# A change to a kernel

A Trainium2 kernel in Tile for eight cores. Each change is traced through the code before it is run; then its result is given, and at the end why.

## The inputs

From the reference program:

~~~python
kernel_name = 'mk_macaron_d1_jaxref_r4_be4fd2'
~~~

The reference program's inputs, by name, type and shape, before any split over the cores:

~~~text
L0_attn_x: bfloat16 [2, 4096, 256]
L0_attn_Wq: bfloat16 [256, 256]
L0_attn_Wk: bfloat16 [256, 256]
L0_attn_Wv: bfloat16 [256, 256]
L0_attn_Wb: bfloat16 [256, 4]
L0_attn_conv_q_w: bfloat16 [256, 1, 4]
L0_attn_conv_k_w: bfloat16 [256, 1, 4]
L0_attn_conv_v_w: bfloat16 [256, 1, 4]
L0_attn_rms_w: bfloat16 [64]
L0_attn_Wo: bfloat16 [256, 256]
L0_ffn_gate_w: bfloat16 [256, 8]
L0_ffn_w1: bfloat16 [8, 256, 128]
L0_ffn_w2: bfloat16 [8, 128, 256]
L0_ffn_w3: bfloat16 [8, 256, 128]
~~~

## The kernel

This version passes the check below. Lines that stand in the diff are not repeated here, as marked.

~~~python
import contextlib
import numpy as np
import ml_dtypes
import concourse.bass as bass
import concourse.tile as tile
from concourse import mybir
ACT = mybir.ActivationFunctionType
OP = mybir.AluOpType
AX = mybir.AxisListType
BF = mybir.dt.bfloat16
F32 = mybir.dt.float32
# ... lines 12 to 17 stand in the diff
    p = np.arange(128)[:, None]
    c = np.arange(128)[None, :]
    cols = {}
    parts = []
    off = 0
    def add(name, arr):
        nonlocal off
        cols[name] = (off, arr.shape[1])
        parts.append(arr.astype(np.float32))
        off += arr.shape[1]
    add("ident", (p == c))
    add("negident", -(p == c).astype(np.float32))
    add("upper", (p <= c))
    bd = ((p // 64) == (c // 64))
    add("bd", bd)
    add("negbd", -bd.astype(np.float32))
    c64 = np.arange(64)[None, :]
    for b in LEV:
        blk, e = c64 // b, c64 % b
        col = blk * 2 * b + e
        add("lev%d" % b, -((p // b % 2 == 1) & (p // (2 * b) == col // (2 * b))).astype(np.float32))
    add("ind", ((p // 64) == np.arange(2)[None, :]))
    add("i64", ((p % 64) == c64))
    add("eye16", np.tile(np.eye(16).reshape(1, 256), (128, 1)))
    return cols, np.concatenate(parts, axis=1).astype(ml_dtypes.bfloat16)
def even(ap, b):
    return ap.rearrange("p u (n two b) -> p u n two b", two=2, b=b)[:, :, :, 0, :]
def odd(ap, b):
    return ap.rearrange("p u (n two b) -> p u n two b", two=2, b=b)[:, :, :, 1, :]
def ev1(ap, b):
# ... lines 48 to 63 stand in the diff
def _kernel(tc, ins, out, st):
    nc = tc.nc
    cols, carr = _consts()
    cdram = nc.inline_tensor(carr, name="consts_tab")
    prm = np.zeros((8, 4), np.float32)
    for r in range(8):
        q = r % 4
        prm[r] = [float(q > 0), float(q > 0), float(q > 1), float(q > 2)]
    pdram = nc.inline_tensor(prm, name="core_tab")
    zdram = nc.inline_tensor(np.zeros((1, 4096), ml_dtypes.bfloat16), name="zero_tab")
    const = st.enter_context(tc.tile_pool(name="const", bufs=1))
    big = st.enter_context(tc.tile_pool(name="big", bufs=1))
    wk = st.enter_context(tc.tile_pool(name="wk", bufs=2))
    wk3 = st.enter_context(tc.tile_pool(name="wk3", bufs=3))
    ps = st.enter_context(tc.tile_pool(name="ps", bufs=3, space=bass.MemoryType.PSUM))
    psy = st.enter_context(tc.tile_pool(name="psy", bufs=2, space=bass.MemoryType.PSUM))
    dram = st.enter_context(tc.tile_pool(name="dram", bufs=1, space=bass.MemoryType.DRAM))
    attst = contextlib.ExitStack()
    att = attst.enter_context(tc.tile_pool(name="att", bufs=1))
    flip = [0]
    solo = [False]
    def psf(shape, dt=F32):
# ... lines 86 to 91 stand in the diff
    x_sb = big.tile([128, 8, 256], BF, name="x_sb")
    xv = ins["L0_attn_x"][0].rearrange("(i p) d -> p i d", p=128)
    C = const.tile([128, carr.shape[1]], BF, name="C")
    gate = const.tile([128, 2, 8], BF, name="gate")
    w1 = const.tile([128, 2, 8, 128], BF, name="w1")
    w3 = const.tile([128, 2, 8, 128], BF, name="w3")
    w2 = const.tile([128, 8, 256], BF, name="w2")
    wqkv = const.tile([128, 2, 3, 256], BF, name="wqkv")
    wb = const.tile([128, 2, 4], BF, name="wb")
    wo = const.tile([128, 2, 256], BF, name="wo")
# ... lines 102 to 116 stand in the diff
    for n, nm in enumerate(("q", "k", "v")):
        nc.sync.dma_start(out=cw[:, 2 * n:2 * n + 2, :], in_=ins["L0_attn_conv_%s_w" % nm].rearrange("(k p) o t -> p k (o t)", p=128))
    nc.sync.dma_start(out=wo[:], in_=ins["L0_attn_Wo"].rearrange("(k p) n -> p k n", p=128))
    rv = ins["L0_attn_rms_w"].rearrange("(p o) -> p o", o=1)
    nc.sync.dma_start(out=rw[0:64], in_=rv)
    nc.sync.dma_start(out=rw[64:128], in_=rv)
    pid = nc.gpsimd.partition_id()
    nc.gpsimd.dma_start(out=prmt[:], in_=pdram[bass.ds(pid, 1), :].to_broadcast([128, 4]))
    vpid = nc.vector.partition_id()
    def cst(name):
        o, n = cols[name]
        return C[:, o:o + n]
    ident = cst("ident")
    nhalf = const.tile([128, 16], F32, name="nhalf")
    nc.gpsimd.memset(nhalf[:], -0.5)
    diag = const.tile([128, 6, 4, 128], BF, name="diag")
    wos = const.tile([128, 2, 256], BF, name="wos")
    def gpow(ap, n, a=None):
        i1 = nhalf[:, 0:n]
        if a:
            i1 = i1.rearrange("p (a b) -> p a b", a=a)
        nc.gpsimd.tensor_tensor(out=ap, in0=ap, in1=i1, op=OP.pow)
    x1 = big.tile([128, 8, 256], F32, name="x1")
    qpt = big.tile([128, 8, 2, 128], BF, name="qpt")
    oloc = big.tile([128, 8, 256], BF, name="oloc")
    ssqe = big.tile([128, 8, 4], F32, name="ssqe")
# ... lines 143 to 152 stand in the diff
    Ua = att.tile([128, 8, 4, 128], BF, name="Ua")
    ktok = att.tile([128, 8, 256], BF, name="ktok")
# ... lines 155 to 165 stand in the diff
    nc.sync.dma_start(out=Ua[:].rearrange("p a b c -> p (a b c)"), in_=zrow)
    for t in ybuf.values():
        nc.sync.dma_start(out=t[:].rearrange("p a b -> p (a b)"), in_=zdram[0:1, 0:1024].to_broadcast([128, 1024]))
    def stats(src, t0, nt):
        mv = wk.tile([128, nt, 2], F32, name="mv")
        for i in range(nt):
            bst = wk3.tile([128, 6], F32, name="bst")
            nc.vector.bn_stats(out=bst[:], in_=src[:, t0 + i, :])
            nc.vector.bn_aggr(out=mv[:, i, :], in_=bst[:])
        rstd = wk.tile([128, nt], F32, name="rstd")
        nc.vector.tensor_scalar(out=rstd[:], in0=mv[:, :, 1], scalar1=EPS, scalar2=None, op0=OP.add)
        gpow(rstd[:], nt)
        return mv, rstd
    def norm_T(src, i, mv, rstd, j, dst, sl, pfn, lo=None):
        xn = wk3.tile([128, 256], BF, name="xn")
        nc.vector.tensor_scalar(out=xn[:], in0=src[:, i, :], scalar1=mv[:, j, 0:1], scalar2=rstd[:, j:j + 1], op0=OP.subtract, op1=OP.mult)
        pt = pfn([128, 2, 128], BF)
        for k in range(2):
            nc.tensor.transpose(pt[:, k, :], xn[:, k * 128:(k + 1) * 128], ident)
        nc.scalar.copy(out=dst[:, :, sl], in_=pt[:])
        if lo is not None:
            xf = wk3.tile([128, 256], F32, name="xf")
            nc.vector.tensor_scalar(out=xf[:], in0=src[:, i, :], scalar1=mv[:, j, 0:1], scalar2=rstd[:, j:j + 1], op0=OP.subtract, op1=OP.mult)
            xl = wk3.tile([128, 256], BF, name="xl")
            nc.gpsimd.tensor_tensor(out=xl[:], in0=xf[:], in1=xn[:], op=OP.subtract)
            pl = pfn([128, 2, 128], BF)
            for k in range(2):
                nc.tensor.transpose(pl[:, k, :], xl[:, k * 128:(k + 1) * 128], ident)
# ... lines 194 to 206 stand in the diff
            for a, xx in enumerate(parts):
                for k in range(2):
                    nc.tensor.matmul(lg[:, i, :], xx[:, k, i * 128:(i + 1) * 128], gate[:, k, :], start=(k == 0 and a == 0),
                                     stop=(k == 1 and a == len(parts) - 1))
        mx = wk.tile([128, nt, 8], F32, name="mx")
        for i in range(nt):
            nc.vector.max(out=mx[:, i, :], in_=lg[:, i, :])
        sh = [128, nt, 8]
        d = wk.tile(sh, F32, name="d")
        nc.vector.tensor_tensor(out=d[:], in0=lg[:], in1=mx[:, :, 0:1].to_broadcast(sh), op=OP.subtract)
        th = wk.tile(sh, F32, name="th")
# ... lines 218 to 224 stand in the diff
        ex = wk.tile(sh, F32, name="ex")
        nc.vector.scalar_tensor_tensor(out=ex[:], in0=th[:], scalar=1.0, in1=den[:], op0=OP.add, op1=OP.mult)
        z = wk.tile([128, nt], F32, name="z")
# ... lines 228 to 237 stand in the diff
        xsl, hl = {}, {}
        def s1(e):
            sb = psf([128, n])
            for i in range(nt):
                nc.tensor.matmul(sb[:, i * 128:(i + 1) * 128], s[:, i, e:e + 1].to_broadcast([128, 128]), ident, start=True, stop=True)
            sbs = wk.tile([128, 1, n], BF, name="sbs")
            nc.scalar.copy(out=sbs[:, 0, :], in_=sb[:])
            xs = wk.tile([128, 2, n], BF, name="xs")
            nc.vector.tensor_tensor(out=xs[:], in0=xT[:], in1=sbs[:].to_broadcast([128, 2, n]), op=OP.mult)
            xsl[e] = xs
        def s2(e):
            xs = xsl.pop(e)
            h1 = psf([128, n])
            h3 = psf([128, n])
            for w, hh in ((w1, h1), (w3, h3)):
                for k in range(2):
                    nc.tensor.matmul(hh[:], w[:, k, e, :], xs[:, k, :], start=(k == 0), stop=(k == 1))
            a = wk.tile([128, n], BF, name="a")
            nc.scalar.activation(out=a[:], in_=h1[:], func=ACT.Silu)
            h = wk3.tile([128, n], BF, name="h")
            nc.vector.tensor_tensor(out=h[:], in0=h3[:], in1=a[:], op=OP.mult)
            hl[e] = h
        def s3(e):
            h = hl.pop(e)
            for i in range(nt):
                nc.tensor.matmul(yb[i // 2][:, i % 2, :], h[:, i * 128:(i + 1) * 128], w2[:, e, :],
                                 start=(e == 0 and i % 2 == 0), stop=(e == 7), skip_group_check=True)
        s1(0)
        for e in range(9):
            if e + 1 < 8:
                s1(e + 1)
            if e < 8:
                s2(e)
            if e >= 1:
# ... lines 272 to 289 stand in the diff
        if j % 3 == 2:
# ... lines 291 to 420 stand in the diff
        Up = Ua[:, 2 * pi:2 * pi + 2].rearrange("p t h c -> p (t h) c")
        for b in LEV:
            nb = 64 // b
            y = ybuf[b, pi % 2]
            py = psa([128, 8, 64])
            for n, (t, h) in enumerate(tl):
# ... lines 427 to 433 stand in the diff
                for n, (t, h) in enumerate(tl):
                    nc.tensor.matmul(pT[:, n, :], Ua[:, t, h, :], ev1(y[:, n, :], b), start=False, stop=True, skip_group_check=True)
                nc.scalar.copy(out=even(Tp, b), in_=pT[:].rearrange("p u (n b) -> p u n b", b=b))
            pU = psa([128, 8, 64])
            if b == 32:
                nc.tensor.matmul(pU[:].rearrange("p u (n b) -> p u n b", b=b), ident, odd(Up, b), start=True, stop=False, skip_group_check=True)
            for n, (t, h) in enumerate(tl):
                nc.tensor.matmul(pU[:, n, :], y[:, n, :], od1(Ua[:, t, h, :], b), start=(b != 32), stop=True, skip_group_check=True)
            pv = pU[:].rearrange("p u (n b) -> p u n b", b=b)
            if b == 16:
                nc.vector.tensor_tensor(out=odd(Up, b), in0=pv, in1=odd(Up, b), op=OP.add)
            elif b == 32:
# ... lines 446 to 452 stand in the diff
        nc.gpsimd.memset(X[0][:], 0.0)
        for pr in range(2):
            nc.gpsimd.tensor_copy(out=X[0][:, pr, 0:128], in_=ident)
    def wu(pi):
        for t in (2 * pi, 2 * pi + 1):
            pw = psa([128, 4, 128])
# ... lines 459 to 465 stand in the diff
            t, pr = 2 * pi + n // 2, n % 2
# ... lines 467 to 473 stand in the diff
            start_chain()
        Xo = X[0]
        Xs[t] = Xo
        px = psa([128, 2, 256])
        Xn = att.tile([128, 2, 256], BF, name="Xc%d" % t)
        for pr in range(2):
            nc.tensor.matmul(px[:, pr, :], MTa[:, t, pr, :], Xo[:, pr, :], start=True, stop=False, skip_group_check=True)
            nc.tensor.matmul(px[:, pr, 128:256], ktok[:, t, pr * 128:(pr + 1) * 128], WUa[:, t, 1, pr * 128:(pr + 1) * 128], start=False, stop=True, skip_group_check=True)
        nc.scalar.copy(out=Xn[:, :, 0:128], in_=px[:, :, 0:128])
        nc.vector.tensor_tensor(out=Xn[:, :, 128:256], in0=px[:, :, 128:256], in1=cst("bd").unsqueeze(1).to_broadcast([128, 2, 128]), op=OP.mult)
        X[0] = Xn
    def qe(pi):
        pq = psa([128, 2, 2, 128])
        for t in (0, 1):
# ... lines 488 to 532 stand in the diff
        if e == 0:
            nc.vector.tensor_copy(out=cwf[:], in_=cw[:])
            nc.vector.tensor_copy(out=rwf[:], in_=rw[:])
        if 1 <= e <= 8:
            for n in range(3 * (e - 1), 3 * e):
# ... lines 538 to 553 stand in the diff
    for pr in range(2):
# ... lines 555 to 572 stand in the diff
        nc.gpsimd.memset(sbd[:], 0.0)
        cc.wait_inc(recv, inc, acquire=[sall[:]])
    ssel = big.tile([128, 3, 2, 2, 64], BF, name="ssel")
    nc.vector.tensor_copy(out=ssel[:].rearrange("p j a b c -> p j (a b c)"), in_=sall[:, bass.ds((vpid // 4) * 4, 3), :])
    for j in range(3):
        for h in range(2):
            hs = slice(64 * h, 64 * h + 64)
            if j:
                nc.vector.scalar_tensor_tensor(out=ptb[hs, j, :, 64 * h:64 * h + 64], in0=ssel[hs, j, :, 0, :], scalar=prmt[hs, 1 + j:2 + j],
                                               in1=iw[hs, j, :].unsqueeze(1).to_broadcast([64, 2, 64]), op0=OP.mult, op1=OP.add)
            nc.vector.tensor_scalar(out=sbd[hs, j, :, 64 * h:64 * h + 64], in0=ssel[hs, j, :, 1, :], scalar1=prmt[hs, 1 + j:2 + j], scalar2=None, op0=OP.mult)
    S0 = sbd[:, 0]
    for j in (1, 2):
        pz = psa([128, 2, 128])
        for pr in range(2):
            nc.tensor.matmul(pz[:, pr, :], ptb[:, j, pr, :], S0[:, pr, :], start=True, stop=True)
        Sn = wk.tile([128, 2, 128], BF, name="Sn")
        nc.vector.tensor_tensor(out=Sn[:], in0=pz[:], in1=sbd[:, j], op=OP.add)
        S0 = Sn
# ... lines 592 to 600 stand in the diff
            for a in range(m):
# ... lines 602 to 608 stand in the diff
            osq = op_.tile([128, 2, 256], F32, name="osq", bufs=2)
            nc.scalar.activation(out=osq[:, 0:m], in_=o[:, i:i + m], func=ACT.Square)
# ... lines 611 to 617 stand in the diff
            nc.vector.tensor_tensor(out=on[:].rearrange("p (h d) -> p h d", h=4), in0=o[:, i, :].rearrange("p (h d) -> p h d", h=4),
                                    in1=ms[:, i, :].unsqueeze(2).to_broadcast([128, 4, 64]), op=OP.mult)
            pt2 = psa([128, 2, 128], BF)
            for k in range(2):
                nc.tensor.transpose(pt2[:, k, :], on[:, k * 128:(k + 1) * 128], ident)
            oT = op_.tile([128, 2, 128], BF, name="oT", bufs=3)
            nc.scalar.copy(out=oT[:], in_=pt2[:])
            pwo = psa([128, 256])
# ... lines 626 to 644 stand in the diff
~~~

## The check

Each version is built for the chip and then run in the instruction-level simulator with its race detector on. The run must end, and the outputs must be finite and agree with the reference within bounds. A version can fail by a data race, a semaphore race, a deadlock, NaN or inf, wrong values, a read of memory that it has not written, or a refusal by the build. The simulator fills memory that was never written with NaN and refuses most reads of bytes that still belong to an earlier tile. Tile gives a tile its slot at its first write; tiles of one tag take their slots in the order in which the code first writes them, while other ready work may be reordered; a deadlock over slots is found when the kernel is built.

## Change 1, to the kernel above

~~~diff
--- before.py
+++ after.py
@@ -12,6 +12,7 @@
 GROUPS = [list(range(8))]
 EPS = 1e-5
 LEV = (16, 32, 64)
+BL = ((0, 3), (3, 3), (6, 2))
 def input_shard_spec():
     return {"L0_attn_x": ("core_a", ("core_b", "hbm"), None)}
 def _consts():
@@ -48,16 +49,6 @@
     return ap.rearrange("p (n two b) -> p n two b", two=2, b=b)[:, :, 0, :]
 def od1(ap, b):
     return ap.rearrange("p (n two b) -> p n two b", two=2, b=b)[:, :, 1, :]
-def run(*streams):
-    live = [list(x) if isinstance(x, tuple) else [x, 1] for x in streams]
-    while live:
-        for it in list(live):
-            for _ in range(it[1]):
-                try:
-                    next(it[0])
-                except StopIteration:
-                    live.remove(it)
-                    break
 def kernel(tc, ins, outs):
     with contextlib.ExitStack() as st:
         _kernel(tc, ins, outs[0], st)
@@ -86,6 +77,8 @@
         return ps.tile(shape, dt, tag="f", name="mmf")
     def psa(shape, dt=F32):
         flip[0] += 1
+        if solo[0] and flip[0] % 8 < 2:
+            return psy.tile(shape, dt, tag="y", name="y")
         if solo[0] and flip[0] % 2:
             return ps.tile(shape, dt, tag="f", name="mmf")
         return ps.tile(shape, dt, tag="a", name="mma")
@@ -102,15 +95,15 @@
     cw = const.tile([128, 6, 4], BF, name="cw")
     rw = const.tile([128, 1], BF, name="rw")
     prmt = const.tile([128, 4], F32, name="prmt")
-    nc.sync.dma_start(out=x_sb[:, 7:8, :], in_=xv[:, 7:8, :])
+    nc.sync.dma_start(out=x_sb[:, 1:4, :], in_=xv[:, 0:3, :])
+    nc.scalar.dma_start(out=x_sb[:, 0:1, :], in_=xv[:, 7:8, :])
     nc.scalar.dma_start(out=C[:], in_=cdram[:, :])
     nc.sync.dma_start(out=gate[:], in_=ins["L0_ffn_gate_w"].rearrange("(k p) e -> p k e", p=128))
-    nc.sync.dma_start(out=x_sb[:, 0:4, :], in_=xv[:, 0:4, :])
+    nc.sync.dma_start(out=x_sb[:, 4:8, :], in_=xv[:, 3:7, :])
     for k in range(2):
         nc.scalar.dma_start(out=w1[:, k], in_=ins["L0_ffn_w1"][:, k * 128:(k + 1) * 128, :].rearrange("e p h -> p e h"))
         nc.sync.dma_start(out=w3[:, k], in_=ins["L0_ffn_w3"][:, k * 128:(k + 1) * 128, :].rearrange("e p h -> p e h"))
     nc.sync.dma_start(out=w2[:], in_=ins["L0_ffn_w2"].rearrange("e h d -> h e d"))
-    nc.sync.dma_start(out=x_sb[:, 4:7, :], in_=xv[:, 4:7, :])
     for n, nm in enumerate(("Wq", "Wk", "Wv")):
         nc.sync.dma_start(out=wqkv[:, :, n, :], in_=ins["L0_attn_" + nm].rearrange("(k p) n -> p k n", p=128))
     nc.sync.dma_start(out=wb[:], in_=ins["L0_attn_Wb"].rearrange("(k p) n -> p k n", p=128))
@@ -143,10 +136,9 @@
     xnT = att.tile([128, 2, 1024], BF, name="xnT")
     u = att.tile([128, 6, 1027], BF, name="u")
     kT = att.tile([128, 2, 1024], BF, name="kT")
-    vT = att.tile([128, 2, 512], BF, name="vT")
     qT = att.tile([128, 2, 1024], BF, name="qT")
-    qbd = att.tile([128, 2, 2, 512], BF, name="qbd")
-    kbd = att.tile([128, 4, 2, 2, 128], BF, name="kbd")
+    qbd = att.tile([128, 2, 2, 384], BF, name="qbd")
+    kbd = att.tile([128, 3, 2, 2, 128], BF, name="kbd")
     ATa = att.tile([128, 8, 4, 128], BF, name="ATa")
     AQa = att.tile([128, 8, 4, 128], BF, name="AQa")
     Ta = att.tile([128, 8, 4, 128], BF, name="Ta")
@@ -155,11 +147,10 @@
     kvb = att.tile([128, 8, 2, 256], BF, name="kvb")
     WUa = att.tile([128, 8, 2, 256], BF, name="WUa")
     MTa = att.tile([128, 8, 2, 128], BF, name="MTa")
-    QeTa = att.tile([128, 8, 2, 128], BF, name="QeTa")
     cbv = att.tile([128, 8, 2, 4], F32, name="cbv")
     ybuf = {(b, n): att.tile([128, 8, 128], BF, name="ybuf%d_%d" % (b, n)) for b in LEV for n in range(2)}
     zrow = zdram[0:1, :].to_broadcast([128, 4096])
-    zhalf = zdram[0:1, 0:2048].to_broadcast([128, 2048])
+    zhalf = zdram[0:1, 0:1536].to_broadcast([128, 1536])
     nc.sync.dma_start(out=qbd[:].rearrange("p a b c -> p (a b c)"), in_=zhalf)
     nc.sync.dma_start(out=kbd[:].rearrange("p i a b c -> p (i a b c)"), in_=zhalf)
     nc.sync.dma_start(out=Ta[:].rearrange("p a b c -> p (a b c)"), in_=zrow)
@@ -194,13 +185,11 @@
             nc.scalar.copy(out=lo[:, :, sl], in_=pl[:])
     def gating(src, t0, nt, exact):
         n = nt * 128
-        xT = wk.tile([128, 2, n], BF, name="xT")
+        xT = wk3.tile([128, 2, n], BF, name="xT")
         xL = att.tile([128, 2, n], BF, name="xL") if exact else None
         mv, rstd = stats(src, t0, nt)
-        yield
         for i in range(nt):
             norm_T(src, t0 + i, mv, rstd, i, xT, slice(i * 128, i * 128 + 128), psf, xL)
-            yield
         lg = psf([128, nt, 8])
         parts = (xT, xL) if exact else (xT,)
         for i in range(nt):
@@ -218,7 +207,6 @@
         nc.scalar.activation(out=th[:], in_=d[:], func=ACT.Tanh, scale=0.5)
         sel = wk.tile(sh, F32, name="sel")
         nc.vector.tensor_tensor(out=sel[:], in0=lg[:], in1=mx[:, :, 1:2].to_broadcast(sh), op=OP.is_ge)
-        yield
         den = wk.tile(sh, F32, name="den")
         nc.vector.tensor_scalar(out=den[:], in0=th[:], scalar1=-1.0, scalar2=1.0, op0=OP.mult, op1=OP.add)
         nc.vector.reciprocal(out=den[:], in_=den[:])
@@ -228,10 +216,10 @@
         nc.vector.tensor_reduce(out=z[:], in_=ex[:], axis=AX.X, op=OP.add)
         nc.vector.reciprocal(out=z[:], in_=z[:])
         nc.vector.tensor_tensor(out=ex[:], in0=ex[:], in1=sel[:], op=OP.mult)
-        s = wk.tile(sh, BF, name="s")
+        s = wk3.tile(sh, BF, name="s")
         nc.vector.tensor_tensor(out=s[:], in0=ex[:], in1=z[:].unsqueeze(2).to_broadcast(sh), op=OP.mult)
-        yield (xT, s)
-    def experts(src, t0, nt, dst, xT, s, extra=None):
+        return xT, s
+    def experts(src, t0, nt, dst, xT, s, rot=0, extra=None):
         n = nt * 128
         ny = (nt + 1) // 2
         yb = [psy.tile([128, 2, 256], F32, tag="y", name="y") for _ in range(ny)]
@@ -272,18 +260,13 @@
                 s3(e - 1)
             if extra:
                 extra(e)
-            yield
         for j in range(ny):
             m = min(2, nt - 2 * j)
-            nc.vector.scalar_tensor_tensor(out=dst[:, t0 + 2 * j:t0 + 2 * j + m, :], in0=yb[j][:, 0:m, :], scalar=0.5,
-                                           in1=src[:, t0 + 2 * j:t0 + 2 * j + m, :], op0=OP.mult, op1=OP.add)
-        yield
-    def ffn(src, t0, nt, dst, exact, extra=None):
-        r = None
-        for r in gating(src, t0, nt, exact):
-            yield
-        yield from experts(src, t0, nt, dst, r[0], r[1], extra)
-    def proj_j(g, j, lo, hi):
+            d0 = (t0 + 2 * j - rot) % 8
+            for a, n in ((0, m),) if d0 + m <= 8 else ((0, 1), (1, 1)):
+                nc.vector.scalar_tensor_tensor(out=dst[:, (d0 + a) % 8:(d0 + a) % 8 + n, :], in0=yb[j][:, a:a + n, :], scalar=0.5,
+                                               in1=src[:, t0 + 2 * j + a:t0 + 2 * j + a + n, :], op0=OP.mult, op1=OP.add)
+    def proj(j, lo, hi):
         p = psa([128, hi - lo])
         for k in range(2):
             nc.tensor.matmul(p[:], wqkv[:, k, j // 2, (j % 2) * 128:(j % 2) * 128 + 128], xnT[:, k, lo:hi], start=(k == 0), stop=(k == 1))
@@ -291,130 +274,129 @@
             nc.vector.tensor_copy(out=u[:, j, 3 + lo:3 + hi], in_=p[:])
         else:
             nc.scalar.copy(out=u[:, j, 3 + lo:3 + hi], in_=p[:])
+    def conv(j, lo, hi, dst):
+        p = psa([128, hi - lo])
+        for t in range(4):
+            nc.tensor.matmul(p[:], diag[:, j, t, :], u[:, j, lo + t:hi + t], start=(t == 0), stop=(t == 3))
+        nc.scalar.activation(out=dst, in_=p[:], func=ACT.Silu)
     def lnT(t0, nt):
         mv, rstd = stats(x1, t0, nt)
-        yield
         for i in range(nt):
             norm_T(x1, t0 + i, mv, rstd, i, xnT, slice((t0 + i) * 128, (t0 + i + 1) * 128), psa)
-            yield
     hmine = big.tile([128, 6, 3], BF, name="hmine")
     hall = big.tile([128, 8, 18], BF, name="hall")
     def halo():
-        yield from lnT(7, 1)
+        lnT(7, 1)
         p = psa([128, 6, 3])
         for j in range(6):
             for k in range(2):
                 nc.tensor.matmul(p[:, j, :], wqkv[:, k, j // 2, (j % 2) * 128:(j % 2) * 128 + 128], xnT[:, k, 1021:1024], start=(k == 0), stop=(k == 1))
         nc.vector.tensor_copy(out=hmine[:], in_=p[:])
-        yield
         with tc.collective(replica_groups=GROUPS, shared_outs=[hall[:]], sems=1) as cc:
             (recv,) = cc.sems
             inc = cc.remote_dma_broadcast_einops(hall[:], hmine[:].rearrange("p a b -> p (a b)"), remote_sem=recv, repeat="R p f -> S p R f")
             cc.wait_inc(recv, inc, acquire=[hall[:]])
-        yield
     def halo_in():
         nc.vector.tensor_scalar(out=u[:, :, 0:3].unsqueeze(1), in0=hall[:, bass.ds((vpid + 7) % 8, 1), :].rearrange("p o (a b) -> p o a b", a=6),
                                 scalar1=prmt[:, 0:1], scalar2=None, op0=OP.mult)
-    def prep(g):
-        base = 512 * g
-        cs = slice(base, base + 512)
-        yield from lnT(4 * g, 4 - g)
-        for j in range(6):
-            proj_j(g, j, base, base + 512)
-            yield
-        if g == 0:
+    def kv(b):
+        t0, nt = BL[b]
+        lo, hi = t0 * 128, (t0 + nt) * 128
+        n = hi - lo
+        for j in (2, 3, 4, 5):
+            proj(j, lo, hi)
+        if b == 0:
             halo_in()
-        dstt = (qT, qT, kT, kT, vT, vT)
-        sq = att.tile([128, 4, 512], BF, name="sq")
-        for j in (2, 3, 0, 1, 4, 5):
-            p = psa([128, 512])
-            for t in range(4):
-                nc.tensor.matmul(p[:], diag[:, j, t, :], u[:, j, base + t:base + t + 512], start=(t == 0), stop=(t == 3))
-            nc.scalar.activation(out=dstt[j][:, j % 2, cs if j < 4 else slice(0, 512)], in_=p[:], func=ACT.Silu)
-            if j == 3:
-                nc.gpsimd.tensor_tensor(out=sq[:, 2:4, :], in0=kT[:, :, cs], in1=kT[:, :, cs], op=OP.mult)
-            if j == 1:
-                for h in range(2):
-                    nc.gpsimd.tensor_copy(out=qbd[64 * h:64 * h + 64, :, h, :], in_=qT[64 * h:64 * h + 64, :, cs])
-                nc.gpsimd.tensor_tensor(out=sq[:, 0:2, :], in0=qT[:, :, cs], in1=qT[:, :, cs], op=OP.mult)
-            yield
-        ts = slice(4 * g, 4 * g + 4)
-        pss = psa([128, 4, 8])
-        for i in range(4):
+        vT = att.tile([128, 2, n], BF, name="vT", bufs=2)
+        sq = att.tile([128, 2, n], BF, name="sqk")
+        for j in (2, 3):
+            conv(j, lo, hi, kT[:, j - 2, lo:hi])
+        nc.gpsimd.tensor_tensor(out=sq[:], in0=kT[:, :, lo:hi], in1=kT[:, :, lo:hi], op=OP.mult)
+        for j in (4, 5):
+            conv(j, lo, hi, vT[:, j - 4, :])
+        ts = slice(t0, t0 + nt)
+        pss = psa([128, nt, 8])
+        for i in range(nt):
+            for k in range(2):
+                nc.tensor.matmul(pss[:, i, 4:8], xnT[:, k, lo + i * 128:lo + (i + 1) * 128], wb[:, k, :], start=(k == 0), stop=(k == 1))
             for c in range(2):
-                nc.tensor.matmul(pss[:, i, 2 * c:2 * c + 2], sq[:, 2 + c, i * 128:(i + 1) * 128], cst("ind"), start=True, stop=True)
-            for k in range(2):
-                nc.tensor.matmul(pss[:, i, 4:8], xnT[:, k, base + i * 128:base + (i + 1) * 128], wb[:, k, :], start=(k == 0), stop=(k == 1))
-        bt = wk.tile([128, 4, 4], F32, name="bt")
+                nc.tensor.matmul(pss[:, i, 2 * c:2 * c + 2], sq[:, c, i * 128:(i + 1) * 128], cst("ind"), start=True, stop=True)
+        bt = wk.tile([128, nt, 4], F32, name="bt")
         nc.scalar.activation(out=bt[:], in_=pss[:, :, 4:8], func=ACT.Tanh, scale=0.5)
-        rk = wk.tile([128, 4, 4], F32, name="rk")
+        rk = wk.tile([128, nt, 4], F32, name="rk")
         nc.vector.tensor_copy(out=rk[:], in_=pss[:, :, 0:4])
-        gpow(rk[:], 16, 4)
+        gpow(rk[:], 4 * nt, nt)
         nc.vector.tensor_scalar(out=bt[:], in0=bt[:], scalar1=0.5, scalar2=0.5, op0=OP.mult, op1=OP.add)
         nc.vector.tensor_tensor(out=cbv[:, ts, 1, :], in0=bt[:], in1=rk[:], op=OP.mult)
         nc.vector.tensor_tensor(out=cbv[:, ts, 0, :], in0=cbv[:, ts, 1, :], in1=rk[:], op=OP.mult)
-        yield
-        for i in range(4 * g, 4 * g + 4):
+        for i in range(t0, t0 + nt):
             tk = slice(i * 128, (i + 1) * 128)
             pt = psa([128, 2, 256], BF)
             for k in range(2):
                 nc.tensor.transpose(pt[:, 0, k * 128:(k + 1) * 128], kT[:, k, tk], ident)
-                nc.tensor.transpose(pt[:, 1, k * 128:(k + 1) * 128], vT[:, k, (i % 4) * 128:(i % 4 + 1) * 128], ident)
+                nc.tensor.transpose(pt[:, 1, k * 128:(k + 1) * 128], vT[:, k, (i - t0) * 128:(i - t0 + 1) * 128], ident)
             nc.scalar.copy(out=ktok[:, i, :], in_=pt[:, 0, :])
             nc.vector.tensor_tensor(out=kvb[:, i].rearrange("p n (h d) -> p (n h) d", h=4), in0=pt[:].rearrange("p n (h d) -> p (n h) d", h=4),
                                     in1=cbv[:, i].rearrange("p n h -> p (n h)").unsqueeze(2).to_broadcast([128, 8, 64]), op=OP.mult)
-            yield
             pk = psa([128, 2, 128], BF)
             for k in range(2):
                 nc.tensor.transpose(pk[:, k, :], kvb[:, i, 0, k * 128:(k + 1) * 128], ident)
-            nc.scalar.copy(out=kbd[0:64, i % 4, :, 0, :], in_=pk[0:64])
-            nc.vector.tensor_copy(out=kbd[64:128, i % 4, :, 1, :], in_=pk[64:128])
-            yield
+            nc.scalar.copy(out=kbd[0:64, i - t0, :, 0, :], in_=pk[0:64])
+            nc.vector.tensor_copy(out=kbd[64:128, i - t0, :, 1, :], in_=pk[64:128])
             pa = psa([128, 4, 128])
             for pr in range(2):
-                nc.tensor.matmul(pa[:, 2 * pr:2 * pr + 2, :], kT[:, pr, tk], kbd[:, i % 4, pr], start=True, stop=True)
+                nc.tensor.matmul(pa[:, 2 * pr:2 * pr + 2, :], kT[:, pr, tk], kbd[:, i - t0, pr], start=True, stop=True)
             nc.scalar.copy(out=ATa[:, i], in_=pa[:])
-            yield
-        d1 = dram.tile([128, 256], BF, name="d1_%d" % g)
+    def inv(b, eng):
+        t0, nt = BL[b]
+        np_ = nt * 32
+        d1 = dram.tile([np_, 256], BF, name="d1_%d" % b)
         d1v = d1[:].rearrange("(u k) (e c) -> k e u c", k=8, e=16)
         for k in range(8):
             ks = slice(16 * k, 16 * k + 16)
-            nc.sync.dma_start(out=d1v[k], in_=ATa[ks, 4 * g:4 * g + 4, :, ks].rearrange("e t h c -> e (t h) c"))
-        BT = att.tile([128, 16, 16], BF, name="BT")
+            nc.sync.dma_start(out=d1v[k], in_=ATa[ks, t0:t0 + nt, :, ks].rearrange("e t h c -> e (t h) c"))
+        BT = att.tile([np_, 16, 16], BF, name="BT%d" % (b % 2))
         nc.sync.dma_start(out=BT[:].rearrange("p e c -> p (e c)"), in_=d1[:])
-        yield
-        for i in range(4 * g, 4 * g + 4):
-            tk = slice(i * 128, (i + 1) * 128)
-            pb = psa([128, 4, 128])
-            for pr in range(2):
-                nc.tensor.matmul(pb[:, 2 * pr:2 * pr + 2, :], kT[:, pr, tk], qbd[:, pr, :, (i % 4) * 128:(i % 4 + 1) * 128], start=True, stop=True)
-            nc.vector.tensor_tensor(out=AQa[:, i], in0=pb[:], in1=cst("upper").unsqueeze(1).to_broadcast([128, 4, 128]), op=OP.mult)
-            yield
-        psq = psa([128, 4, 4])
-        for i in range(4):
-            for c in range(2):
-                nc.tensor.matmul(psq[:, i, 2 * c:2 * c + 2], sq[:, c, i * 128:(i + 1) * 128], cst("ind"), start=True, stop=True)
-        nc.vector.tensor_scalar(out=ssqe[:, ts, :], in0=psq[:], scalar1=64.0 * EPS, scalar2=None, op0=OP.mult)
-        yield
-        Tm = att.tile([128, 16, 16], F32, name="Tm")
-        nc.gpsimd.tensor_copy(out=Tm[:].rearrange("p a b -> p (a b)"), in_=cst("eye16"))
-        tmp = att.tile([128, 16, 16], F32, name="tmpm")
+        Tm = att.tile([np_, 16, 16], F32, name="Tm%d" % (b % 2))
+        nc.gpsimd.tensor_copy(out=Tm[:].rearrange("p a b -> p (a b)"), in_=cst("eye16")[0:np_])
+        tmp = att.tile([np_, 16, 16], F32, name="tmpm%d" % (b % 2))
         for j in range(15):
-            sh = [128, 15 - j, j + 1]
-            nc.gpsimd.tensor_tensor(out=tmp[:, j + 1:16, 0:j + 1], in0=BT[:, j, j + 1:16].unsqueeze(2).to_broadcast(sh),
-                                    in1=Tm[:, j, 0:j + 1].unsqueeze(1).to_broadcast(sh), op=OP.mult)
-            nc.gpsimd.tensor_tensor(out=Tm[:, j + 1:16, 0:j + 1], in0=Tm[:, j + 1:16, 0:j + 1], in1=tmp[:, j + 1:16, 0:j + 1], op=OP.subtract)
-        TU = att.tile([128, 2, 16, 16], BF, name="TU")
-        nc.gpsimd.tensor_copy(out=TU[:, 0], in_=Tm[:])
-        nc.gpsimd.tensor_copy(out=TU[:, 1], in_=Tm[:].rearrange("p a b -> p b a"))
-        d2 = dram.tile([128, 2, 256], BF, name="d2_%d" % g)
+            sh = [np_, 15 - j, j + 1]
+            eng.tensor_tensor(out=tmp[:, j + 1:16, 0:j + 1], in0=BT[:, j, j + 1:16].unsqueeze(2).to_broadcast(sh),
+                              in1=Tm[:, j, 0:j + 1].unsqueeze(1).to_broadcast(sh), op=OP.mult)
+            eng.tensor_tensor(out=Tm[:, j + 1:16, 0:j + 1], in0=Tm[:, j + 1:16, 0:j + 1], in1=tmp[:, j + 1:16, 0:j + 1], op=OP.subtract)
+        TU = att.tile([np_, 2, 16, 16], BF, name="TU%d" % (b % 2))
+        eng.tensor_copy(out=TU[:, 0], in_=Tm[:])
+        eng.tensor_copy(out=TU[:, 1], in_=Tm[:].rearrange("p a b -> p b a"))
+        d2 = dram.tile([np_, 2, 256], BF, name="d2_%d" % b)
         nc.sync.dma_start(out=d2[:], in_=TU[:].rearrange("p w a b -> p w (a b)"))
         d2v = d2[:].rearrange("(u k) w (r c) -> w k r u c", k=8, r=16)
         for k in range(8):
             ks = slice(16 * k, 16 * k + 16)
             for w, dst in ((0, Ta), (1, Ua)):
-                nc.sync.dma_start(out=dst[ks, 4 * g:4 * g + 4, :, ks].rearrange("e t h c -> e (t h) c"), in_=d2v[w, k])
-        yield
+                nc.sync.dma_start(out=dst[ks, t0:t0 + nt, :, ks].rearrange("e t h c -> e (t h) c"), in_=d2v[w, k])
+    def qpath(b):
+        t0, nt = BL[b]
+        lo, hi = t0 * 128, (t0 + nt) * 128
+        n = hi - lo
+        for j in (0, 1):
+            proj(j, lo, hi)
+        sq = att.tile([128, 2, n], BF, name="sqq")
+        for j in (0, 1):
+            conv(j, lo, hi, qT[:, j, lo:hi])
+        for h in range(2):
+            nc.gpsimd.tensor_copy(out=qbd[64 * h:64 * h + 64, :, h, 0:n], in_=qT[64 * h:64 * h + 64, :, lo:hi])
+        nc.gpsimd.tensor_tensor(out=sq[:], in0=qT[:, :, lo:hi], in1=qT[:, :, lo:hi], op=OP.mult)
+        for i in range(t0, t0 + nt):
+            pb = psa([128, 4, 128])
+            for pr in range(2):
+                nc.tensor.matmul(pb[:, 2 * pr:2 * pr + 2, :], kT[:, pr, i * 128:(i + 1) * 128], qbd[:, pr, :, (i - t0) * 128:(i - t0 + 1) * 128], start=True, stop=True)
+            nc.vector.tensor_tensor(out=AQa[:, i], in0=pb[:], in1=cst("upper").unsqueeze(1).to_broadcast([128, 4, 128]), op=OP.mult)
+        psq = psa([128, nt, 4])
+        for i in range(nt):
+            for c in range(2):
+                nc.tensor.matmul(psq[:, i, 2 * c:2 * c + 2], sq[:, c, i * 128:(i + 1) * 128], cst("ind"), start=True, stop=True)
+        nc.vector.tensor_scalar(out=ssqe[:, t0:t0 + nt, :], in0=psq[:], scalar1=64.0 * EPS, scalar2=None, op0=OP.mult)
     def levels(pi):
         tl = [(t, h) for t in (2 * pi, 2 * pi + 1) for h in range(4)]
         Tp = Ta[:, 2 * pi:2 * pi + 2].rearrange("p t h c -> p (t h) c")
@@ -427,7 +409,6 @@
                 nc.tensor.matmul(py[:, n, :], ATa[:, t, h, :], ev1(Ta[:, t, h, :], b), start=True, stop=True)
             nc.vector.tensor_tensor(out=even(y[:], b), in0=py[:].rearrange("p u (n b) -> p u n b", b=b),
                                     in1=cst("lev%d" % b).rearrange("p (n b) -> p n b", b=b).unsqueeze(1).to_broadcast([128, 8, nb, b]), op=OP.mult)
-            yield
             if b < 64:
                 pT = psa([128, 8, 64])
                 nc.tensor.matmul(pT[:].rearrange("p u (n b) -> p u n b", b=b), ident, even(Tp, b), start=True, stop=False, skip_group_check=True)
@@ -446,7 +427,6 @@
                 nc.scalar.copy(out=odd(Up, b), in_=pv)
             else:
                 nc.scalar.copy(out=Up[0:64, :, 64:128], in_=pU[0:64])
-            yield
     X = [None]
     def start_chain():
         X[0] = wk.tile([128, 2, 256], BF, name="X")
@@ -459,7 +439,6 @@
             for h in range(4):
                 nc.tensor.matmul(pw[:, h, :], Ua[:, t, h, :], kvb[:, t, :, h * 64:(h + 1) * 64], start=True, stop=True)
             nc.scalar.copy(out=WUa[:, t].rearrange("p w (h d) -> p h w d", h=4), in_=pw[:].rearrange("p h (w d) -> p h w d", w=2))
-            yield
         pm = psa([128, 4, 128])
         nc.tensor.matmul(pm[:], ident, cst("negident").unsqueeze(1).to_broadcast([128, 4, 128]), start=True, stop=False, skip_group_check=True)
         for n in range(4):
@@ -467,7 +446,6 @@
             nc.tensor.matmul(pm[:, n, :], WUa[:, t, 0, pr * 128:(pr + 1) * 128], ktok[:, t, pr * 128:(pr + 1) * 128], start=False, stop=True, skip_group_check=True)
         nc.vector.tensor_tensor(out=MTa[:, 2 * pi:2 * pi + 2].rearrange("p t a b -> p (t a) b"), in0=pm[:],
                                 in1=cst("negbd").unsqueeze(1).to_broadcast([128, 4, 128]), op=OP.mult)
-        yield
     Xs = {}
     def chain(t):
         if X[0] is None:
@@ -488,45 +466,26 @@
             for hh in range(4):
                 h = hh % 2
                 nc.tensor.matmul(pq[64 * h:64 * h + 64, t, hh // 2, :], WUa[:, 2 * pi + t, 0, hh * 64:(hh + 1) * 64], AQa[:, 2 * pi + t, hh, :], start=True, stop=True)
-        nc.vector.tensor_tensor(out=QeTa[:, 2 * pi:2 * pi + 2], in0=qT[:, :, 256 * pi:256 * pi + 256].rearrange("p a (t c) -> p t a c", t=2),
+        q = att.tile([128, 2, 2, 128], BF, name="QeT", bufs=2)
+        nc.vector.tensor_tensor(out=q[:], in0=qT[:, :, 256 * pi:256 * pi + 256].rearrange("p a (t c) -> p t a c", t=2),
                                 in1=pq[:], op=OP.subtract)
-        yield
-    def outs_(pi):
+        return q
+    def outs_(pi, QeT):
         pp = psa([128, 2, 2, 128])
         po = psa([128, 2, 256])
         for n in range(2):
             t = 2 * pi + n
             for pr in range(2):
-                nc.tensor.matmul(pp[:, n, pr, :], Xs[t][:, pr, 0:128], QeTa[:, t, pr, :], start=True, stop=True)
+                nc.tensor.matmul(pp[:, n, pr, :], Xs[t][:, pr, 0:128], QeT[:, n, pr, :], start=True, stop=True)
         for n in range(2):
             t = 2 * pi + n
             for pr in range(2):
-                nc.tensor.matmul(po[:, n, pr * 128:(pr + 1) * 128], QeTa[:, t, pr, :], Xs[t][:, pr, 128:256], start=True, stop=False, skip_group_check=True)
+                nc.tensor.matmul(po[:, n, pr * 128:(pr + 1) * 128], QeT[:, n, pr, :], Xs[t][:, pr, 128:256], start=True, stop=False, skip_group_check=True)
                 for h in range(2):
                     hh = 2 * pr + h
                     nc.tensor.matmul(po[:, n, hh * 64:(hh + 1) * 64], AQa[:, t, hh, :], WUa[:, t, 1, hh * 64:(hh + 1) * 64], start=False, stop=True, skip_group_check=True)
         nc.scalar.copy(out=qpt[:, 2 * pi:2 * pi + 2], in_=pp[:])
         nc.vector.tensor_copy(out=oloc[:, 2 * pi:2 * pi + 2, :], in_=po[:])
-        yield
-    def lv(g):
-        a, b = levels(2 * g), levels(2 * g + 1)
-        for _ in range(6):
-            next(a, None)
-            next(b, None)
-            yield
-        next(a, None)
-        next(b, None)
-    def post(g):
-        for pi in (2 * g, 2 * g + 1):
-            yield from wu(pi)
-            for t in (2 * pi, 2 * pi + 1):
-                chain(t)
-                yield
-    def late(g):
-        for pi in (2 * g, 2 * g + 1):
-            yield from qe(pi)
-        for pi in (2 * g, 2 * g + 1):
-            yield from outs_(pi)
     cwf = const.tile([128, 6, 4], F32, name="cwf")
     rwf = const.tile([128, 1], F32, name="rwf")
     def weights_prep(e):
@@ -538,16 +497,40 @@
                 nc.vector.tensor_scalar(out=diag[:, n // 4, n % 4, :], in0=ident, scalar1=cwf[:, n // 4, n % 4:n % 4 + 1], scalar2=None, op0=OP.mult)
         if e == 8:
             nc.vector.tensor_scalar(out=wos[:], in0=wo[:], scalar1=rwf[:], scalar2=None, op0=OP.mult)
-    run(ffn(x_sb, 7, 1, x1, True))
-    run(ffn(x_sb, 0, 4, x1, True, weights_prep), halo())
-    run(ffn(x_sb, 4, 3, x1, True), (prep(0), 3))
+    ga = gating(x_sb, 0, 4, True)
+    gb = gating(x_sb, 4, 4, True)
+    experts(x_sb, 0, 4, x1, *ga, rot=1, extra=weights_prep)
+    halo()
+    experts(x_sb, 4, 4, x1, *gb, rot=1)
+    lnT(0, 3)
+    kv(0)
+    inv(0, nc.gpsimd)
     solo[0] = True
-    run(prep(1), lv(0))
-    def first():
-        yield from post(0)
-        yield from late(0)
-    run(lv(1), first())
-    run(post(1))
+    lnT(3, 4)
+    kv(1)
+    inv(1, nc.gpsimd)
+    kv(2)
+    inv(2, nc.vector)
+    levels(0)
+    wu(0)
+    chain(0)
+    chain(1)
+    levels(1)
+    levels(2)
+    levels(3)
+    wu(1)
+    chain(2)
+    chain(3)
+    wu(2)
+    chain(4)
+    chain(5)
+    wu(3)
+    chain(6)
+    chain(7)
+    for b in range(3):
+        qpath(b)
+    for pi in range(4):
+        outs_(pi, qe(pi))
     smine = big.tile([128, 2, 2, 64], BF, name="smine")
     Xl = X[0]
     ptp = psa([128, 2, 128], BF)
@@ -555,18 +538,18 @@
         nc.tensor.transpose(ptp[:, pr, :], Xl[:, pr, 0:128], ident)
     for h in range(2):
         hs = slice(64 * h, 64 * h + 64)
-        nc.vector.tensor_copy(out=smine[hs, :, 0, :], in_=ptp[hs, :, 64 * h:64 * h + 64])
+        mark = nc.vector.tensor_copy(out=smine[hs, :, 0, :], in_=ptp[hs, :, 64 * h:64 * h + 64])
         nc.scalar.copy(out=smine[hs, :, 1, :], in_=Xl[hs, :, 128 + 64 * h:128 + 64 * h + 64])
     sall = big.tile([128, 8, 256], BF, name="sall")
     with tc.collective(replica_groups=GROUPS, shared_outs=[sall[:]], sems=1) as cc:
         (recv,) = cc.sems
         inc = cc.remote_dma_broadcast_einops(sall[:], smine[:].rearrange("p a b c -> p (a b c)"), remote_sem=recv, repeat="R p f -> S p R f")
-        run(late(1))
         iw = big.tile([128, 3, 64], F32, name="iw")
-        for j in range(3):
-            om = wk.tile([128, 1], F32, name="om")
-            nc.vector.tensor_scalar(out=om[:], in0=prmt[:, 1 + j:2 + j], scalar1=-1.0, scalar2=1.0, op0=OP.mult, op1=OP.add)
-            nc.vector.tensor_scalar(out=iw[:, j, :], in0=cst("i64"), scalar1=om[:], scalar2=None, op0=OP.mult)
+        with tc.issue_after(mark.ins):
+            for j in range(3):
+                om = wk.tile([128, 1], F32, name="om")
+                nc.vector.tensor_scalar(out=om[:], in0=prmt[:, 1 + j:2 + j], scalar1=-1.0, scalar2=1.0, op0=OP.mult, op1=OP.add)
+                nc.vector.tensor_scalar(out=iw[:, j, :], in0=cst("i64"), scalar1=om[:], scalar2=None, op0=OP.mult)
         ptb = big.tile([128, 3, 2, 128], BF, name="ptb")
         sbd = big.tile([128, 3, 2, 128], BF, name="sbd")
         nc.gpsimd.memset(ptb[:], 0.0)
@@ -592,9 +575,9 @@
     attst.close()
     op_ = st.enter_context(tc.tile_pool(name="outp", bufs=1, reuse_waits="tile"))
     ostage = op_.tile([128, 8, 256], BF, name="ostage")
-    ob = [op_.tile([128, 4, 256], F32, name="o%d" % g) for g in range(2)]
+    ob = op_.tile([128, 8, 256], F32, name="o")
     def fin(t0, nt):
-        o = ob[t0 // 4]
+        o = ob[:, t0:t0 + nt]
         for i in range(0, nt, 2):
             m = min(2, nt - i)
             pc = psa([128, m, 256])
@@ -602,7 +585,6 @@
                 for pr in range(2):
                     nc.tensor.matmul(pc[:, a, pr * 128:(pr + 1) * 128], qpt[:, t0 + i + a, pr, :], S0[:, pr, :], start=True, stop=True)
             nc.vector.tensor_tensor(out=o[:, i:i + m, :], in0=pc[:], in1=oloc[:, t0 + i:t0 + i + m, :], op=OP.add)
-            yield
         ms = wk.tile([128, nt, 4], F32, name="ms")
         for i in range(0, nt, 2):
             m = min(2, nt - i)
@@ -611,7 +593,6 @@
             nc.vector.tensor_reduce(out=ms[:, i:i + m, :].rearrange("p t h -> p (t h)"), in_=osq[:, 0:m].rearrange("p t (h d) -> p (t h) d", h=4), axis=AX.X, op=OP.add)
         nc.vector.scalar_tensor_tensor(out=ms[:], in0=ms[:], scalar=1.0 / 64, in1=ssqe[:, t0:t0 + nt, :], op0=OP.mult, op1=OP.add)
         gpow(ms[:], 4 * nt, nt)
-        yield
         for i in range(nt):
             t = t0 + i
             on = op_.tile([128, 256], BF, name="on", bufs=3)
@@ -626,19 +607,21 @@
             for k in range(2):
                 nc.tensor.matmul(pwo[:], oT[:, k, :], wos[:, k, :], start=(k == 0), stop=(k == 1))
             nc.vector.tensor_tensor(out=x1[:, t, :], in0=pwo[:], in1=x1[:, t, :], op=OP.add)
-            yield
     ov = out[:, :, :].flatten().rearrange("(r i p d) -> p r i d", r=8, i=8, p=128)
-    def send(g):
-        oall = op_.tile([128, 8, 4, 256], BF, name="oall%d" % g)
+    def send(t0, nt):
+        oall = op_.tile([128, 8, nt, 256], BF, name="oall%d" % t0)
         with tc.collective(replica_groups=GROUPS, shared_outs=[oall[:]], sems=1) as cc:
             (recv,) = cc.sems
-            inc = cc.remote_dma_broadcast_einops(oall[:].rearrange("p r i d -> p r (i d)"), ostage[:, 4 * g:4 * g + 4].rearrange("p i d -> p (i d)"),
+            inc = cc.remote_dma_broadcast_einops(oall[:].rearrange("p r i d -> p r (i d)"), ostage[:, t0:t0 + nt].rearrange("p i d -> p (i d)"),
                                                  remote_sem=recv, repeat="R p f -> S p R f")
             cc.wait_inc(recv, inc, acquire=[oall[:]])
         for r in range(8):
-            nc.sync.dma_start(out=ov[:, r, 4 * g:4 * g + 4], in_=oall[:, r])
-    run(fin(0, 4))
-    run(ffn(x1, 0, 4, ostage, False), fin(4, 4))
-    send(0)
-    run(ffn(x1, 4, 4, ostage, False))
-    send(1)
+            nc.sync.dma_start(out=ov[:, r, t0:t0 + nt], in_=oall[:, r])
+    G2 = ((0, 4), (4, 2), (6, 2))
+    gs = []
+    for t0, nt in G2:
+        fin(t0, nt)
+        gs.append(gating(x1, t0, nt, False))
+    for (t0, nt), g in zip(G2, gs):
+        experts(x1, t0, nt, ostage, *g)
+        send(t0, nt)
~~~

### Trace

1. The hunks, in order.
- `BL` added; `run` removed.
- `psa` sends `flip % 8 < 2` to tag "y" once `solo` is set.
- The x loads are rotated by one tile.
- `vT`, `qbd`, `kbd` and `QeTa` are shrunk or moved; `zhalf` becomes 1536 wide.
- `xT` and `s` move to `wk3`. The generators become plain functions.
- `experts` gains `rot`.
- `prep` is split into `kv`, `inv` and `qpath`; `inv` tiles have 96 or 64 partitions.
- `QeT` becomes a tile with `bufs=2`. The driver order is new, with `issue_after(mark.ins)`.
- `ob` becomes one tile; `fin`, `gating` and `send` run over three groups.

2. Rotation. `x_sb[:, 0]` holds token tile 7, `x_sb[:, 1:4]` tiles 0..2, `x_sb[:, 4:8]` tiles 3..6. In `experts`, t0=0, j=0: d0 = -1 % 8 = 7 and m=2, so 9 > 8 selects pieces `((0, 1), (1, 1))`. Dst 7 gets src 0, and dst 0 gets src 1. j=1: dst 1:3 from src 2:4. t0=4: dst 3:5 from 4:6, then 5:7 from 6:8. All eight are written once. With rot=0, t0=6 gives d0+m=8, one piece. The loop rebinds `n`, which `s1` and `s2` close over, but they run only earlier. Closed.

3. Are any `yield` lines left, turning a plain call into an unused generator? Those of `gating`, `experts`, `lnT`, `halo`, `levels`, `wu`, `qe`, `outs_` and `fin` are all among the removed lines. `gating` ends in `return xT, s`, which `*ga` unpacks.

4. Bytes of `u` and `xnT`. `halo()` runs `lnT(7, 1)`, which needs `x1[:, 7]`, written by the first `experts`, and fills xnT 896:1024. `lnT(0, 3)` and `lnT(3, 4)` fill the rest. `kv(0)` writes u columns 3:387 for j 2..5, and `halo_in` writes 0:3 for all six j. `conv` reads lo+t to hi+t, so 0:387. `kv(1)` reads 384:771 and writes 387:771; `kv(2)` reads 768:1027 and writes 771:1027. `qpath` does the same for j 0 and 1 before its own `conv`. Nothing is read unwritten.

5. `kbd` and `qbd`. 3*2*2*128 = 1536 and 2*2*384 = 1536, both equal to `zhalf`. Indices `i - t0` reach 2. For b=2 only 0:256 of `qbd` is rewritten, and i-t0 in 0..1 reads just that. The off-diagonal zeros are never overwritten.

6. `inv`. np_ is 96, 96, 64; u = 12, 12, 8, equal to nt*4. `d1v[k]` is [16, u, 16], matching `ATa[ks, t0:t0+nt, :, ks]`. `eye16` has 128 identical rows, so `[0:np_]` is right. For j=0, tmp[:, 1:16, 0:1] is written and then read; at j=14, only row 15. `inv(2, nc.vector)` reuses the b=0 slots (`BT0` and the others). That tag holds 96- and 64-partition tiles, of equal bytes per partition, and b=2 waits for the release of b=0. The in-place subtract has identical in and out patterns, and all inputs start at partition 0. Could a DVE pair with two SBUF inputs hang? The Trainium skill's VectorE page ties that hang to inputs starting in different quadrants, and these start in the same one. The DRAM tiles `d1_%d` and `d2_%d` are distinct per b.

7. Consumers. `levels(1)` covers tiles 2 and 3, from b=0 and b=1; `levels(3)` covers 6 and 7, from b=2. All three `inv` calls precede them. `ybuf` for pi=2 reuses pi=0's, ordered by tracked accesses; only even blocks are rewritten, so zeros stay. `chain` runs 0..7 in order, so `Xs[7]` is Xc6 and `Xl` is Xc7, each with its own tag. `AQa` and `qT` are filled by `qpath` before `qe` and `outs_`. `QeT` has two slots and each is read by the next `outs_`.

8. PSUM. Tags f, a and y take 3+3+2 = 8 banks. Does the y tag in `psa` deadlock with `yb`? The second `experts` has y tiles whose release depends only on its own final vector ops, and later y writes come after those in code order. In `outs_`, `pp` and `po` may both be y (flips 8k and 8k+1), which needs two slots and has two. At the end every `fin` psa precedes the first `s3` write. `s2` holds h1 and h3 while the next `sb` comes, three f slots as in its own order.

9. Accumulation bits. In `pss` the `wb` pair finishes (k=0 start, k=1 stop) before the `ind` matmuls with `start=True`. The Trainium skill's PSUM page says `first_mm` clears bits over the bank, not data, so finished columns survive. In `yb`, start at even i clears the bank and odd i overwrites onto clear bits. Both hold.

10. `wk3` slots. `ga` and `gb` hold two of three; at the end three gatings hold xT and s, exactly three. Each is first written in code order, after earlier holders' `experts`. `xL` has one slot, read by `ga`'s `lg` before `gb` writes it. No cycle.

11. SBUF space, rounding each tile up to 32 bytes per partition. const: C 1154 columns = 2336, w1/w3/w2 12288, wqkv 3072, wo and wos 2048, diag 6144, small ones 384; total 26272. big: x_sb, qpt, oloc, sall 16384, x1 8192, smine 512, ssel, ptb, sbd 4608, iw 768, small 480; total 30944. wk: 6720 per buffer, 13440. wk3: 5216 per buffer (xT 2048, xf and h 2048, xn and xl 1024, s 64, bst 32), 15648.

12. att: xnT, kT, qT, ktok, MTa 20480; u 12352; qbd and kbd 6144; ATa, AQa, Ta, Ua 32768; kvb and WUa 16384; cbv 256; ybuf 12288; xL 2048; vT 3072; sqk and sqq 3072; BT, Tm, tmpm, TU pairs 7168; Xc 8192; QeT 2048; total 126272. Sum 212576 bytes. The Trainium skill's SBUF page leaves about 208 KiB, that is about 212,800, so about 200 bytes remain. The earlier version adds to 210976, so growth is 1600. It fits, narrowly, unless the builder reserves more. After `attst.close()`, the three `oall` tiles take 16384+8192+8192, as much as before.

13. The exchanges. `mark` is the last DVE copy into `smine`, before the collective, so the edge from the iw instructions points backwards: no cycle. `sall` is still waited on by `cc.wait_inc(recv, inc, acquire=[sall[:]])`. Removing `late(1)` takes no wait away; `qpt`, `oloc` and `ssqe` are made earlier. The three `send` calls have their own `oall%d` and one `recv` each, and every core runs the same order.

14. `fin`. `o` is `ob[:, t0:t0 + nt]`, indexed locally by i, as is `ms`, and `ssqe` and `x1` use t0 consistently. `gating(x1, t0, nt, False)` reads x1 after `fin` has updated those tiles. `ov` slices match `oall[:, r]`, [128, nt, 256].

15. Forecast. No fault is found. The riskiest new access is the rotated `dst` write, closed by `d0 = (t0 + 2 * j - rot) % 8` with its split pieces; next comes the space total with about 200 bytes spare. A pass is expected, and a refusal for lack of space is the leading alternative.

Verdict before the run: it passes the check (chance of passing: 77 in 100).

### Result

The version passed the check.

## Why change 1 passed

A near version deadlocked:

~~~text
concourse.bass_interp.DeadlockException: Deadlock detected!
Tile xT_2473 (needed by I-2489, InstTensorCopy from kernel.py::177) is waiting for a slot of tag 'xT' (without tag= or offset=, a tile's tag is its name) of pool 'wk' (bufs=2); all of that tag's slots are held by xT_2285, xT_2391.
If the tiles on a line above must be live at the same time, raise bufs= for their tag or give some of them another tag.
Core 0, ins I-2497, InstMatmult from kernel.py::199 deadlocked waiting for instruction I-2489, InstTensorCopy from kernel.py::177 to complete in instruction I-2497
[cut]
~~~

From that version to this one (the hunks that bear on the fault; 4 others are left out):

~~~diff
--- before.py
+++ after.py
@@ -187,5 +186,5 @@
     def gating(src, t0, nt, exact):
         n = nt * 128
-        xT = wk.tile([128, 2, n], BF, name="xT")
+        xT = wk3.tile([128, 2, n], BF, name="xT")
         xL = att.tile([128, 2, n], BF, name="xL") if exact else None
         mv, rstd = stats(src, t0, nt)
@@ -218,5 +217,5 @@
         nc.vector.reciprocal(out=z[:], in_=z[:])
         nc.vector.tensor_tensor(out=ex[:], in0=ex[:], in1=sel[:], op=OP.mult)
-        s = wk.tile(sh, BF, name="s")
+        s = wk3.tile(sh, BF, name="s")
         nc.vector.tensor_tensor(out=s[:], in0=ex[:], in1=z[:].unsqueeze(2).to_broadcast(sh), op=OP.mult)
         return xT, s
~~~

The place that breaks most easily is the number of gating results alive together. The last loop, `gs.append(gating(x1, t0, nt, False))`, runs three times over `G2` before any `experts` call. Each result's `xT` is still read by `s1`, in `in0=xT[:]`, and each `s` by the `s1` matmuls. So three tiles of each tag are live at once. `xT = wk3.tile(...)` and `s = wk3.tile(...)` draw on a pool opened with `bufs=3`, so the third gating finds a slot without waiting for an `experts` call that comes later in the code.

The near version had both in `wk`, with `bufs=2`. Its message says `xT_2473` waits for a slot of tag 'xT' of pool 'wk' (bufs=2), held by `xT_2285` and `xT_2391`; these are likely the first two groups' tiles. Their last readers are likely in the later `experts` calls, queued behind the third gating's work: the message shows a stuck matmul, `I-2497`, waiting on the copy `I-2489`. The rule is in the message itself: tiles of one tag that are live together need that many bufs, or some of them another tag. `s` had the same count. Turning `QeTa` into a two-slot `QeT` frees 2048 bytes of SBUF, since 4096 become 2048; that covers the third `xT` slot, also 2048 bytes, but not the 64 bytes of the third `s` slot.

On a chip. No chip run of this version is shown, and a pass in the simulator leaves that open.

The trace in hindsight. The forecast was right. Step 10 decided it: three gatings, three slots of `wk3`.

Step 8 is false at "flips 8k and 8k+1": counting the `psa` calls, `pp` and `po` take flips 137 and 138, 140 and 141, 143 and 144, 146 and 147, so they are never both y. The y pairs there are `pq` with `pp` at 136 and 137, and `po` with the next `pq` at 144 and 145; two y slots cover two live tiles in any case, so its conclusion holds.

The sums of steps 11 and 12 recount from the printed lines to 212576 bytes, about 200 short of about 212,800; whether the builder reserves more was left open, and the result settles that the space suffices. It also settles the doubt about the y tag in `psa`.

To carry over. When interleaved streams become plain calls that collect results in a list before any is consumed, count how many tiles of each tag stay live across the list and compare that with that tag's `bufs`.
